# Transformer layer: normalised grouped causal attention with rotary embedding, then gated MLP

A Trainium2 kernel in raw Bass, and a series of changes to it. Each change is traced through the code, then its result is given.

The kernel runs one layer over 2048 tokens, held as 16 blocks of 128 and 4 chunks of 512, with each engine following its own instruction stream and hand-placed semaphores ordering them. `attention_plan` lists the attention work (scores "S", values "V", transposes "T", output projection "O", weight transposes "W"), and the tensor and vector engines walk that same list. "S", "T", "O" and "W" rotate through three two-bank PSUM pairs, with `SLOT` naming the pair and `FREED` the semaphore count of its previous user; value sums accumulate in banks 6 and 7. After each of a chunk's four passes the vector engine copies the sums to `yraw`, SP moves them by DMA into `ynum` and `yden`, `normalise` divides, and `out_projection` multiplies by `wo`. The gated MLP then runs per chunk on quantised weights, with GpSimd summing squares for the RMS scale.

## The inputs

The reference program's inputs, by name, type and shape:

~~~text
L0_attn_x: float32 [1, 2048, 256]
L0_attn_Wq: float32 [256, 256]
L0_attn_bq: float32 [256]
L0_attn_Wk: float32 [256, 64]
L0_attn_bk: float32 [64]
L0_attn_Wv: float32 [256, 64]
L0_attn_bv: float32 [64]
L0_attn_Wo: float32 [256, 256]
L0_attn_bo: float32 [256]
L0_attn_alpha: float32 [16]
L0_ffn_w_gate_up: float32 [2048, 256]
L0_ffn_w_proj: float32 [256, 1024]
~~~

## The kernel

This version passes the check below. Parts that the changes do not touch are left out, as marked.

~~~python
import concourse.bass as bass
from concourse import mybir
from contextlib import ExitStack
import numpy as np
T, C = 2048, 256
HEADS, GROUPS, D = 16, 4, 16
RATIO = HEADS // GROUPS
F = 4 * C
BLK = 128
NBLK = T // BLK
CH = 512
NCH = T // CH
BPC = CH // BLK
KV = GROUPS * D
QK = C + KV
QKV = C + 2 * KV
QKH = HEADS + GROUPS
PARTS = 6
SPLIT = PARTS * D
ROWS = SPLIT + 3
HSTR = 100
LAG = 2
PRING = 3
GW = 64
WPIECE = 512
WCOLS = (2 * F // 128) * C + (C // 128) * F
NPIECE = WCOLS // WPIECE
GU_PIECES = (2 * F // 128) * C // WPIECE
PIECE_PASS = [(2, 0), (2, 1), (2, 2)] + [(3, 0)] * 2 + [(3, 1)] * 2 + [(3, 2)] * 2 + [(3, 3)] * 3
BOUND_OK = 40.0
TURN_AHEAD = [[1], []] + [[2, 3]] + [[p + 1] for p in range(3, NBLK // 2 - 1)] + [[]]
def attention_plan():
    steps = [(c, i, sb) for c in range(NCH) for i in range(RATIO) for sb in range(BPC * (c + 1))]
    plan = [("T", 0, k) for k in range(5)] + [("R", 0)]
    first = {}
    for n, (c, i, sb) in enumerate(steps):
        first.setdefault(c, n)
    for n, (c, i, sb) in enumerate(steps):
        if n == first[c] and c > 0:
            plan.append(("R", c))
        plan.append(("S", n))
        if n >= LAG:
            plan.append(("V", n - LAG))
        if c + 1 < NCH:
            left = first[c + 1] - 1 - n
            if left < 5:
                plan.append(("T", c + 1, 4 - left))
        if c > 0 and n == first[c] + 8:
            plan.append(("O", c - 1))
        if c == NCH - 1 and n in (first[c] + 56, first[c] + 58, first[c] + 60):
            plan.append(("W", (n - first[c] - 56) // 2))
    for n in range(len(steps) - LAG, len(steps)):
        plan.append(("V", n))
    return steps, plan
def layer_kernel(nc, x_d, wq_d, bq_d, wk_d, bk_d, wv_d, bv_d, wo_d, bo_d, alpha_d, wgu_d, wp_d,
                 cos_d, sin_d, out_d):
    f32, bf16, f16, i32 = mybir.dt.float32, mybir.dt.bfloat16, mybir.dt.float16, mybir.dt.int32
    ALU, ACT, AX = mybir.AluOpType, mybir.ActivationFunctionType, mybir.AxisListType
    steps, plan = attention_plan()
    NSTEP = len(steps)
# ... lines 61 to 67 left out
    with ctx:
        def sb(name, shape, dt):
            return ctx.enter_context(nc.sbuf_tensor(name, shape, dt))
        def sem(name):
            return ctx.enter_context(nc.semaphore(name))
# ... lines 73 to 76 left out
        wo = sb("wo", [128, 2, C], f32)
        bqkv = sb("bqkv", [128, QKV], f32)
        bo = sb("bo", [128, C], f32)
        alpha = sb("alpha", [128, HEADS], f32)
# ... lines 81 to 114 left out
        nva = sb("nva", [128, BPC * QKH], f32)
        nvb = sb("nvb", [128, BPC * QKH], f32)
        nvy = sb("nvy", [128, BPC * QKH], f32)
        rstd = sb("rstd", [128, NBLK], f32)
        gsum = sb("gsum", [128, WPIECE // GW], f32)
# ... lines 120 to 125 left out
        NHT = F // 128
        HR = 6
        SS_BANK = 1
        DLAG = 4
# ... lines 130 to 132 left out
        pp = ctx.enter_context(nc.psum_tensor("pp", [128, 8, 512], f32))
        def pair(slot):
            return pp[:, 2 * slot:2 * slot + 2, :]
        def pair16(slot):
            return pair(slot).rearrange("p b t -> p (b t)").bitcast(bf16)
        def acc(i):
            return pp[:, 6 + i % 2, :]
        x_in = [sem(f"x_in{c}") for c in range(NCH)]
        wqkv_in, small_in, wo_in, w_in = sem("wqkv_in"), sem("small_in"), sem("wo_in"), sem("w_in")
        const_ready = sem("const_ready")
        pool_step = sem("pool_step")
        dve_step = sem("dve_step")
        rstd_ready = sem("rstd_ready")
        xn_ready = sem("xn_ready")
        xT_psum = sem("xT_psum")
        xT_ready = sem("xT_ready")
        xh_ready = sem("xh_ready")
        xl_ready = sem("xl_ready")
        qkv_psum = sem("qkv_psum")
        qkv_ready = sem("qkv_ready")
        v_ready = sem("v_ready")
        stack_ready = sem("stack_ready")
        turned = sem("turned")
        turned_out = sem("turned_out")
        scores_ready = sem("scores_ready")
        probs_ready = sem("probs_ready")
        masked = sem("masked")
        values_done = sem("values_done")
        acc_out = sem("acc_out")
        y_in = [sem("y_in0"), sem("y_in1")]
        y_ready = sem("y_ready")
        o_psum, o_out = sem("o_psum"), sem("o_out")
        xbo_ready = sem("xbo_ready")
        w_cast = sem("w_cast")
        w_quant = sem("w_quant")
        w_turned, w_turned_out = sem("w_turned"), sem("w_turned_out")
        rm_scores, rm_done = sem("rm_scores"), sem("rm_done")
        rm_turned, rm_turned_out = sem("rm_turned"), sem("rm_turned_out")
        rm_step, rm_written = sem("rm_step"), sem("rm_written")
        big_ready = sem("big_ready")
        gate_psum, up_psum = sem("gate_psum"), sem("up_psum")
        silu_ready, h_ready, h1_ready, res_ready, h2_ready, h3_ready = (
            sem(n) for n in ("silu_ready", "h_ready", "h1_ready", "res_ready", "h2_ready", "h3_ready"))
        sq_ready, ssum_ready, ss_psum = sem("sq_ready"), sem("ssum_ready"), sem("ss_psum")
        ss_out = sem("ss_out")
        down_done = sem("down_done")
        final_ready = sem("final_ready")
        out_done = sem("out_done")
        block = ctx.enter_context(nc.Block())
        ring = []
        users = []
        s_no = t_no = o_no = w_no = 0
        for e in plan:
            if e[0] == "S":
                for p in range(2):
                    users.append((("S", e[1], p), (probs_ready, 2 * e[1] + p + 1)))
            elif e[0] == "T":
                t_no += 1
                users.append((e, (turned_out, t_no)))
            elif e[0] == "O":
                o_no += 1
                users.append((e, (o_out, o_no)))
            elif e[0] == "W":
                w_no += 1
                users.append((e, (w_turned_out, w_no)))
        SLOT = {u: k % 3 for k, (u, _) in enumerate(users)}
        FREED = {u: (users[k - 3][1] if k >= 3 else None) for k, (u, _) in enumerate(users)}
        MASKED = {}
# ... lines 201 to 203 left out
        LASTV = {}
        for n, (c, i, s) in enumerate(steps):
            LASTV[(c, i)] = n
        NT = 5
        PIECES = {(c, i): [] for c in range(NCH) for i in range(RATIO)}
        for k in range(NPIECE):
            PIECES[PIECE_PASS[k]].append(k)
        def offset(n):
            c, _, s = steps[n]
            return max(0, (s - BPC * c) * BLK)
        @block.sync
        def _(sp):
            for c in range(NCH):
                sp.dma_start(x[:, BPC * c:BPC * (c + 1), :], x_v[:, BPC * c:BPC * (c + 1), :]).then_inc(x_in[c], 16)
            for u in range(2):
                for t in range(2):
                    i = 2 * t + u
                    sp.dma_start(wo[64 * u:64 * u + 64, t, :],
                                 wo_d.rearrange("(g i d) n -> i g d n", i=RATIO, d=D)[i]).then_inc(wo_in, 16)
            def load_weights(k):
                if k < GU_PIECES:
                    src = wgu_v[:, 2 * k:2 * k + 2, :]
                    dst = w32[:, :].rearrange("p (r c) -> p r c", c=C)
                else:
                    j = k - GU_PIECES
                    src = wp_v[:, j // 2, (j % 2) * WPIECE:(j % 2 + 1) * WPIECE]
                    dst = w32[:, :]
                sp.dma_start(dst, src).then_inc(w_in, 16)
            load_weights(0)
            for c in range(NCH):
                for i in range(RATIO):
                    for k in PIECES[(c, i)]:
                        if k + 1 < NPIECE:
                            sp.wait_ge(w_cast, k + 1)
                            load_weights(k + 1)
                    sp.wait_ge(acc_out, RATIO * c + i + 1)
                    if i == 0 and c:
                        sp.wait_ge(o_psum, c)
                    half = slice(64 * (i % 2), 64 * (i % 2) + 64)
                    sp.dma_start(ynum[half, i // 2, :], yraw[0:128:2, i % 2, :]).then_inc(y_in[i % 2], 16)
                    sp.dma_start(yden[half, i // 2, :], yraw[1:128:2, i % 2, :]).then_inc(y_in[i % 2], 16)
            for c in range(NCH):
                sp.wait_ge(final_ready, c + 1)
                sp.dma_start(out_v[:, BPC * c:BPC * (c + 1), :], x[:, BPC * c:BPC * (c + 1), :]).then_inc(out_done, 16)
            sp.wait_ge(out_done, 16 * NCH)
        @block.gpsimd
        def _(pool):
            steps_done = [0]
            def link(ins):
                steps_done[0] += 1
                ins.then_inc(pool_step, 1)
                pool.wait_ge(pool_step, steps_done[0])
            link(nc.gpsimd.memset(identf[:], 0.0))
            link(nc.gpsimd.affine_select(out=identf[:], in_=identf[:], compare_op=ALU.not_equal, fill=1.0, base=0,
                                         pattern=[[-1, 128]], channel_multiplier=1))
            nc.gpsimd.tensor_copy(identb[:], identf[:])
            link(nc.gpsimd.memset(upneg[:], 0.0))
            nc.gpsimd.affine_select(out=upneg[:], in_=upneg[:], compare_op=ALU.is_ge, fill=-3e38, base=0,
                                    pattern=[[-1, 128]], channel_multiplier=1)
            nc.gpsimd.memset(ones[:], 1.0)
            nc.gpsimd.memset(qs[:, :, HEADS:QKH, SPLIT:ROWS], 1.0)
            nc.gpsimd.memset(vst[:, :, :, 1:2 * D:2], 1.0).then_inc(const_ready, 1)
            for c in range(NCH):
                pool.wait_ge(rstd_ready, 1 if c == 0 else 2)
                for b in range(BPC * c, BPC * (c + 1)):
                    nc.gpsimd.tensor_scalar(xn[:, b, :], x[:, b, :], rstd[:, b:b + 1], nmr[:, b:b + 1],
                                            ALU.mult, ALU.add).then_inc(xn_ready, 1)
            pool.wait_ge(small_in, 16 * 7)
            for c in range(NCH):
                pool.wait_ge(qkv_ready, BPC * (c + 1))
                nc.gpsimd.tensor_tensor(
                    vst[:, BPC * c:BPC * (c + 1), :, 0:2 * D:2],
                    qkv_v[:, BPC * c:BPC * (c + 1), QK:QKV].rearrange("p n (g d) -> p n g d", g=GROUPS),
                    bqkv[:, None, QK:QKV].broadcast_to([128, BPC, KV]).rearrange("p n (g d) -> p n g d", g=GROUPS),
                    ALU.add).then_inc(v_ready, 1)
            for c in range(NCH):
                cols = slice(CH * c, CH * (c + 1))
                pool.wait_ge(xh_ready, CH // (2 * BLK) * (c + 1))
                nc.gpsimd.tensor_tensor(xl[:, :, cols], xT[:, :, cols], xh[:, :, cols], ALU.subtract).then_inc(xl_ready, 1)
            for n, (c, i, s) in enumerate(steps):
                if n in MASKED:
                    off = offset(n)
                    for p in range(2):
                        pool.wait_ge(probs_ready, 2 * n + p + 1)
                        v = probs_v[:, n % PRING, 2 * p:2 * p + 2, off:off + BLK]
                        nc.gpsimd.affine_select(out=v, in_=v, compare_op=ALU.is_ge, fill=0.0, base=0,
                                                pattern=[[0, 2], [1, BLK]], channel_multiplier=-1).then_inc(masked, 1)
                if s == BPC * c + BPC - 1 and i == 0:
                    nc.gpsimd.tensor_tensor(x[:, BPC * c:BPC * (c + 1), :], x[:, BPC * c:BPC * (c + 1), :],
                                            bo[:, None, :].broadcast_to([128, BPC, C]), ALU.add).then_inc(xbo_ready, 1)
            for n in range(NCH * NHT):
                c, ht = divmod(n, NHT)
                pool.wait_ge(sq_ready, n + 1)
                if ht == 0:
                    if c >= 2:
                        pool.wait_ge(ss_psum, c - 1)
                    nc.gpsimd.tensor_copy(ssum[:, c % 2, :], sq[:, n % 2, :]).then_inc(ssum_ready, 1)
                else:
                    pool.wait_ge(ssum_ready, n)
                    nc.gpsimd.tensor_tensor(ssum[:, c % 2, :], ssum[:, c % 2, :], sq[:, n % 2, :],
                                            ALU.add).then_inc(ssum_ready, 1)
        @block.scalar
        def _(act):
            act.dma_start(wqkv[:, :, 0:C], wq_d.rearrange("(a p) n -> p a n", p=128)).then_inc(wqkv_in, 16)
            act.dma_start(wqkv[:, :, C:QK], wk_d.rearrange("(a p) n -> p a n", p=128)).then_inc(wqkv_in, 16)
            act.dma_start(wqkv[:, :, QK:QKV], wv_d.rearrange("(a p) n -> p a n", p=128)).then_inc(wqkv_in, 16)
            for dst, src, w in ((bqkv[:, 0:C], bq_d, C), (bqkv[:, C:QK], bk_d, KV), (bqkv[:, QK:QKV], bv_d, KV),
                                (bo[:, :], bo_d, C), (alpha[:, :], alpha_d, HEADS)):
                act.dma_start(dst, src[None, :].broadcast_to([128, w])).then_inc(small_in, 16)
            act.dma_start(cost[:, :, :], cos_v).then_inc(small_in, 16)
            act.dma_start(sint[:, :, :], sin_v).then_inc(small_in, 16)
            def x_turned(pb):
                act.wait_ge(xT_psum, pb + 1)
                src = pp[:, pb % 2, :].rearrange("p (a t) -> p a t", a=2)
                cols = slice(2 * BLK * pb, 2 * BLK * (pb + 1))
                nc.scalar.copy(xT[:, :, cols], src).then_inc(xT_ready, 1)
                nc.scalar.copy(xh[:, :, cols], src).then_inc(xh_ready, 1)
            x_turned(0)
            for pb in range(NBLK // 2):
                for p in TURN_AHEAD[pb]:
                    x_turned(p)
                for b in (2 * pb, 2 * pb + 1):
                    act.wait_ge(qkv_psum, b + 1)
                    nc.scalar.copy(qkv_v[:, b, :], pp[:, 2 + b % 4, 0:QKV]).then_inc(qkv_ready, 1)
            for n in range(NSTEP):
                off = offset(n)
# ... lines 330 to 336 left out
            N = NCH * NHT
# ... lines 338 to 357 left out
        def _(dve):
            count = [0]
            def link(ins):
                count[0] += 1
                ins.then_inc(dve_step, 1)
                dve.wait_ge(dve_step, count[0])
            def rsqrt(y, v, a, b):
                link(nc.vector.tensor_single_scalar(b.bitcast(i32), v.bitcast(i32), 1, ALU.logical_shift_right))
                link(nc.vector.tensor_scalar(y.bitcast(i32), b.bitcast(i32), -1.0, float(0x5f3759df), ALU.mult, ALU.add))
                for _ in range(3):
                    link(nc.vector.tensor_tensor(a, y, y, ALU.mult))
                    link(nc.vector.scalar_tensor_tensor(out=b, in0=a, scalar=-0.5, in1=v, op0=ALU.mult, op1=ALU.mult))
                    link(nc.vector.scalar_tensor_tensor(out=y, in0=b, scalar=1.5, in1=y, op0=ALU.add, op1=ALU.mult))
            def statistics(b0, b1):
# ... lines 372 to 378 left out
                link(ins)
                link(nc.vector.tensor_scalar(n2[:, b0:b1], mv[:, b0:b1, 1], 1e-5, None, ALU.add))
                rsqrt(rstd[:, b0:b1], n2[:, b0:b1], nva[:, b0:b1], nvb[:, b0:b1])
                nc.vector.scalar_tensor_tensor(out=nmr[:, b0:b1], in0=mv[:, b0:b1, 0], scalar=-1.0, in1=rstd[:, b0:b1],
                                               op0=ALU.mult, op1=ALU.mult).then_inc(rstd_ready, 1)
            def guard():
                link(nc.vector.scalar_tensor_tensor(out=ash[:, :], in0=alpha[:, :], scalar=-1.0, in1=alpha[:, :],
                                                    op0=ALU.mult, op1=ALU.min))
                link(nc.vector.tensor_reduce(amax[:, :], ash[:, :], AX.X, ALU.min))
                nc.vector.tensor_scalar(bigf[:, :], amax[:, :], -BOUND_OK, None, ALU.is_lt).then_inc(big_ready, 1)
                nc.vector.memset(gsum[:, :], 0.0).then_inc(rm_done, 1)
                d = [qs[:, :, 0:HEADS, SPLIT + k] for k in range(3)]
                rest = nva[:, 0:BPC * HEADS].rearrange("p (n h) -> p n h", n=BPC)
                full = ash[:, None, :].broadcast_to([128, BPC, HEADS])
                link(nc.vector.tensor_copy(d[0], full))
                link(nc.vector.tensor_tensor(rest, full, d[0], ALU.subtract))
                link(nc.vector.tensor_copy(d[1], rest))
                link(nc.vector.tensor_tensor(d[2], rest, d[1], ALU.subtract))
            NH = BPC * QKH
            def heads(t):
                return t[:, :].rearrange("p (n h d) -> p n h d", n=BPC, d=D)
            def flat(t):
                return t[:, :].rearrange("p (h d) -> p h d", d=D)
            def rope_a(c):
                dve.wait_ge(qkv_ready, BPC * (c + 1))
                ra_n = ra[:, :].rearrange("p (n c) -> p n c", n=BPC)
                link(nc.vector.tensor_tensor(ra_n, qkv_v[:, BPC * c:BPC * (c + 1), 0:QK],
                                             bqkv[:, None, 0:QK].broadcast_to([128, BPC, QK]), ALU.add))
                link(nc.vector.tensor_tensor(rb[:, :], ra[:, :], ra[:, :], ALU.mult))
                link(nc.vector.tensor_reduce(n2[:, 0:NH], flat(rb), AX.X, ALU.add))
                link(nc.vector.tensor_scalar(nvy[:, :], n2[:, :], 1e-30, None, ALU.max))
                root = rb[:, 0:NH]
                rsqrt(root, nvy[:, :], nva[:, :], nvb[:, :])
                link(nc.vector.tensor_tensor(nva[:, :], n2[:, :], root, ALU.mult))
                link(nc.vector.tensor_scalar(nvb[:, :], nva[:, :], 1e-6, None, ALU.add))
                link(nc.vector.reciprocal(n2[:, :], nvb[:, :]))
                n2q = n2[:, :].rearrange("p (n h) -> p n h", n=BPC)[:, :, 0:HEADS]
                link(nc.vector.tensor_tensor(n2q, n2q, alpha[:, None, :].broadcast_to([128, BPC, HEADS]), ALU.mult))
                link(nc.vector.tensor_tensor(flat(ra), flat(ra), n2[:, :, None].broadcast_to([128, NH, D]), ALU.mult))
            def rope_b(c):
                b0 = BPC * c
                for tb in range(BPC):
                    sw = heads(ra)[:, tb].rearrange("p h (e o) -> p h e o", o=2)[:, :, :, ::-1]
                    ins = nc.vector.tensor_tensor(
                        heads(rb)[:, tb].rearrange("p h (e o) -> p h e o", o=2), sw,
                        sint[:, b0 + tb, :].rearrange("p (e o) -> p e o", o=2)[:, None, :, :].broadcast_to([128, QKH, D // 2, 2]),
                        ALU.mult)
                link(ins)
                link(nc.vector.tensor_tensor(heads(ra), heads(ra),
                                             cost[:, b0:b0 + BPC, None, :].broadcast_to([128, BPC, QKH, D]), ALU.mult))
                link(nc.vector.tensor_tensor(ra[:, :], ra[:, :], rb[:, :], ALU.add))
            def rope_c(c):
                if c:
                    dve.wait_ge(turned, NT * c)
                def slots(h0, h1, first, last, stride=1):
                    s = qs[:, :, h0:h1, 0:SPLIT].rearrange("p n h (s d) -> p n h s d", d=D)
                    return [s[:, :, :, k, :] for k in range(first, last + 1, stride)]
                val, rest = heads(ra), heads(rb)
                q, k = slice(0, HEADS), slice(HEADS, QKH)
                q1, q2, q3 = slots(0, HEADS, 0, 2), slots(0, HEADS, 3, 4), slots(0, HEADS, 5, 5)
                k1, k2, k3 = slots(HEADS, QKH, 1, 5, 2), slots(HEADS, QKH, 2, 4, 2), slots(HEADS, QKH, 0, 0)
                nc.vector.tensor_copy(q1[0], val[:, :, q, :])
                link(nc.vector.tensor_copy(k1[0], val[:, :, k, :]))
                nc.vector.tensor_tensor(rest[:, :, q, :], val[:, :, q, :], q1[0], ALU.subtract)
                link(nc.vector.tensor_tensor(rest[:, :, k, :], val[:, :, k, :], k1[0], ALU.subtract))
                nc.vector.tensor_copy(q2[0], rest[:, :, q, :])
                link(nc.vector.tensor_copy(k2[0], rest[:, :, k, :]))
                nc.vector.tensor_tensor(q3[0], rest[:, :, q, :], q2[0], ALU.subtract)
                nc.vector.tensor_tensor(k3[0], rest[:, :, k, :], k2[0], ALU.subtract)
                for d, s in ((q1[1], q1[0]), (q1[2], q1[0]), (q2[1], q2[0]), (k1[1], k1[0]), (k1[2], k1[0]), (k2[1], k2[0])):
                    ins = nc.vector.tensor_copy(d, s)
                ins.then_inc(stack_ready, 1)
            def turn_out(c, k, src):
                if k == 0:
                    return nc.vector.tensor_copy(
                        kst[0:ROWS, :, CH * c:CH * (c + 1)].rearrange("p g (n t) -> p n g t", n=BPC),
                        src[0:ROWS, :].rearrange("p (n g t) -> p n g t", n=BPC, g=GROUPS))
                tb = k - 1
                return nc.vector.tensor_copy(qst[0:ROWS, c % 2, :, BLK * tb:BLK * (tb + 1)],
                                             src[0:ROWS, :].rearrange("p (h t) -> p h t", h=HEADS))
            def quantise(k):
                G = WPIECE // GW
                dve.wait_ge(w_in, 16 * (k + 1))
                if k:
                    dve.wait_ge(w_quant, k)
                def g3(t):
                    return t.rearrange("p (g w) -> p g w", w=GW)
                nc.vector.tensor_copy(wb[:, :], w32[:, :]).then_inc(w_cast, 1)
                dve.wait_ge(w_cast, k + 1)
                link(nc.vector.tensor_reduce(gsum[:, :], g3(wb[:, :]), AX.X, ALU.add, apply_absolute_value=True))
                link(nc.vector.tensor_scalar(gsc[:, :], gsum[:, :], 1.0 / GW, None, ALU.mult))
                link(nc.vector.tensor_scalar(gsc[:, :], gsc[:, :], 1e-8, None, ALU.max))
                link(nc.vector.tensor_scalar(gthr[:, :], gsc[:, :], 257.0 / 512.0, None, ALU.mult))
                link(nc.vector.tensor_scalar(gthn[:, :], gthr[:, :], -1.0, None, ALU.mult))
                nc.vector.tensor_tensor(g3(wpos[:, :]), g3(wb[:, :]), gthr[:, :, None].broadcast_to([128, G, GW]), ALU.is_gt)
                link(nc.vector.tensor_tensor(g3(wneg[:, :]), g3(wb[:, :]), gthn[:, :, None].broadcast_to([128, G, GW]), ALU.is_lt))
                link(nc.vector.tensor_tensor(wpos[:, :], wpos[:, :], wneg[:, :], ALU.subtract))
                link(nc.vector.tensor_tensor(g3(wpos[:, :]), g3(wpos[:, :]), gsc[:, :, None].broadcast_to([128, G, GW]), ALU.mult))
                link(nc.vector.tensor_tensor(wneg[:, :], wpos[:, :], wb[:, :], ALU.subtract))
                nc.vector.tensor_tensor(wq[:, WPIECE * k:WPIECE * (k + 1)], wb[:, :], wneg[:, :], ALU.add).then_inc(w_quant, 1)
            def normalise(c):
                for k in range(2):
                    dve.wait_ge(y_in[k], 64 * (c + 1))
                link(nc.vector.reciprocal(yden[:, :, :], yden[:, :, :]))
                nc.vector.tensor_tensor(ynum[:, :, :], ynum[:, :, :], yden[:, :, :], ALU.mult).then_inc(y_ready, 1)
            def row_maxima(c):
                links = [2 if c == tb == 0 else 3 for tb in range(BPC)]
                links = [n + 4 for n in links]
                per_head = sum(links)
                before = sum(HEADS * sum((6 if cc == tb == 0 else 7) for tb in range(BPC)) for cc in range(c))
                base = c * HEADS * BPC
                m, parts = nva[:, 0:4], gsc[:, 0:3]
                with nc.vector.Fori(0, GROUPS) as g:
                    with nc.vector.Fori(0, RATIO) as i:
                        for tb in range(BPC):
                            width = CH * c + BLK * (tb + 1)
                            s = pp[:, 0:4, :].rearrange("p b t -> p (b t)")
                            done = [g * (RATIO * per_head) + i * per_head + (before + sum(links[0:tb]) + k + 1)
                                    for k in range(links[tb])]
                            def then(ins):
                                ins.then_inc(rm_step, 1)
                                dve.wait_ge(rm_step, done.pop(0))
                            dve.wait_ge(rm_scores, g * (RATIO * BPC) + i * BPC + (base + tb + 1))
                            then(nc.vector.tensor_tensor(rb[:, 0:BLK], s[:, width - BLK:width], upneg[:, :], ALU.add))
                            then(nc.vector.tensor_reduce(m[:, 0:1], rb[:, 0:BLK], AX.X, ALU.max, negate=True))
                            if width > BLK:
                                then(nc.vector.tensor_reduce(m[:, 1:2], s[:, 0:width - BLK], AX.X, ALU.max, negate=True))
                                nc.vector.tensor_tensor(m[:, 0:1], m[:, 0:1], m[:, 1:2], ALU.min).then_inc(rm_done, 1)
                            else:
                                nc.vector.tensor_copy(m[:, 2:3], m[:, 0:1]).then_inc(rm_done, 1)
                            dve.wait_ge(rm_done, g * (RATIO * BPC) + i * BPC + (base + tb + 2))
                            then(nc.vector.tensor_copy(parts[:, 0:1], m[:, 0:1]))
                            then(nc.vector.tensor_tensor(m[:, 1:2], m[:, 0:1], parts[:, 0:1], ALU.subtract))
                            then(nc.vector.tensor_copy(parts[:, 1:2], m[:, 1:2]))
                            then(nc.vector.tensor_tensor(parts[:, 2:3], m[:, 1:2], parts[:, 1:2], ALU.subtract))
                            nc.vector.tensor_copy(qs[:, tb, bass.ds(g * RATIO + i, 1), SPLIT:ROWS],
                                                  parts[:, None, :]).then_inc(rm_written, 1)
                            dve.wait_ge(rm_written, g * (RATIO * BPC) + i * BPC + (base + tb + 1))
                for tb in range(BPC):
                    dve.wait_ge(rm_turned, BPC * c + tb + 1)
                    turn_out(c, tb + 1, pair16(2)).then_inc(rm_turned_out, 1)
            def inverse_rms(c):
                dve.wait_ge(ss_psum, c + 1)
                msq, inv, a, b = n2[:, 0:BPC], nvy[:, 0:BPC], nva[:, 0:BPC], nvb[:, 0:BPC]
                nc.vector.tensor_scalar(msq, pp[:, SS_BANK, 0:BPC], 1.0 / F, float(np.finfo(np.float32).eps),
                                        ALU.mult, ALU.add).then_inc(ss_out, 1)
                dve.wait_ge(ss_out, c + 1)
                rsqrt(inv, msq, a, b)
            def final(c):
                dve.wait_ge(down_done, NHT * (c + 1))
                for tb in range(BPC):
                    xb = x[:, BPC * c + tb, :]
                    ins = nc.vector.scalar_tensor_tensor(out=xb, in0=pp[:, 4 + tb, 0:C], scalar=nvy[:, tb:tb + 1],
                                                         in1=xb, op0=ALU.mult, op1=ALU.add)
                ins.then_inc(final_ready, 1)
# ... lines 534 to 543 left out
            for e in plan:
                if e[0] == "T":
                    _, c, k = e
                    if c == 1 and k == 0:
                        dve.wait_ge(xl_ready, NCH)
                    t_no += 1
                    dve.wait_ge(turned, t_no)
                    turn_out(c, k, pair16(SLOT[e])).then_inc(turned_out, 1)
                elif e[0] == "R":
# ... lines 553 to 558 left out
                elif e[0] == "O":
                    c = e[1]
                    dve.wait_ge(xbo_ready, c + 1)
                    dve.wait_ge(o_psum, c + 1)
                    rows = x[:, BPC * c:BPC * (c + 1), :]
                    nc.vector.tensor_tensor(rows, pair(SLOT[e]).rearrange("p b (n c) -> p (b n) c", c=C), rows,
                                            ALU.add).then_inc(o_out, 1)
                elif e[0] == "W":
                    u = e[1]
                    dve.wait_ge(w_turned, u + 1)
                    src = pair16(SLOT[e])
                    if u < 2:
                        ins = nc.vector.tensor_copy(wguT[:, :, F * u:F * (u + 1)], src.rearrange("p (a h) -> p a h", a=2))
                    else:
                        ins = nc.vector.tensor_copy(wpT[:, :, :], src.rearrange("p (h c) -> p h c", c=C))
                    ins.then_inc(w_turned_out, 1)
                elif e[0] == "V":
                    n = e[1]
                    c, i, s = steps[n]
                    if c and i == 0 and s == 3:
                        normalise(c - 1)
                    if n == LASTV[(c, i)]:
                        dve.wait_ge(values_done, n + 1)
                        p = RATIO * c + i
                        if p >= 2:
                            dve.wait_ge(y_in[i % 2], 32 * (p // 2))
                        nc.vector.tensor_copy(yraw[:, i % 2, :], acc(i)).then_inc(acc_out, 1)
                        if c + 1 < NCH and i == 0:
                            rope_b(c + 1)
                        if c + 1 < NCH and i == 1:
                            rope_c(c + 1)
                        if i == RATIO - 1 and c + 2 < NCH:
                            rope_a(c + 2)
                        for k in PIECES.get((c, i + 1) if i < RATIO - 1 else (c + 1, 0), []):
                            quantise(k)
            normalise(NCH - 1)
            dve.wait_ge(o_psum, NCH)
            dve.wait_ge(xbo_ready, NCH)
            rows = x[:, BPC * (NCH - 1):NBLK, :]
            nc.vector.tensor_tensor(rows, pair(2).rearrange("p b (n c) -> p (b n) c", c=C), rows,
                                    ALU.add).then_inc(o_out, 1)
            N = NCH * NHT
            for n in range(N + 3):
                if n % NHT == 2 and n > NHT:
                    inverse_rms(n // NHT - 1)
                if n < N:
                    dve.wait_ge(silu_ready, n + 1)
                    dve.wait_ge(up_psum, n + 1)
# ... lines 607 to 609 left out
                    nc.vector.tensor_tensor(hbuf[:, n % 3, :], silu[:, n % 2, :], pp[:, 2 * (n % 2) + 1, :],
                                            ALU.mult).then_inc(h_ready, 1)
                if 1 <= n <= N:
                    m = n - 1
# ... lines 614 to 627 left out
        def _(pe):
            mm = nc.tensor.matmul
            def x_turn(pb):
                if pb >= 2:
                    pe.wait_ge(xh_ready, pb - 1)
                pe.wait_ge(xn_ready, 2 * pb + 2)
                for a in range(2):
                    for b in range(2):
                        ins = nc.tensor.transpose(pp[:, pb % 2, (2 * a + b) * BLK:(2 * a + b + 1) * BLK],
                                                  xn[:, 2 * pb + b, 128 * a:128 * (a + 1)], identf[:, :])
                ins.then_inc(xT_psum, 1)
# ... lines 639 to 641 left out
            for pb in range(NBLK // 2):
# ... lines 643 to 645 left out
                for b in (2 * pb, 2 * pb + 1):
                    if b >= 4:
                        pe.wait_ge(qkv_ready, b - 3)
                    for a in range(2):
                        ins = mm(pp[:, 2 + b % 4, 0:QKV], xT[:, a, BLK * b:BLK * (b + 1)], wqkv[:, a, :],
# ... lines 651 to 654 left out
            def turn(c, k, dst):
                for h in range(HEADS):
                    src = qs[:, h // GROUPS, HEADS + h % GROUPS, 0:ROWS] if k == 0 else qs[:, k - 1, h, 0:ROWS]
                    ins = nc.tensor.transpose(dst[0:ROWS, BLK * h:BLK * (h + 1)], src, identb[:, :])
                return ins
            def row_scores(c):
                base = c * HEADS * BPC
                with nc.tensor.Fori(0, GROUPS) as g:
                    with nc.tensor.Fori(0, RATIO) as i:
                        for tb in range(BPC):
                            width = CH * c + BLK * (tb + 1)
                            pe.wait_ge(rm_done, g * (RATIO * BPC) + i * BPC + (base + tb + 1))
                            for k in range(0, width, 512):
                                w = min(512, width - k)
                                ins = mm(pp[:, k // 512, 0:w],
                                         stacks[0:SPLIT, bass.ds((g * RATIO + i) * CH + ((c % 2) * HEADS * CH + BLK * tb), BLK)],
                                         stacks[0:SPLIT, bass.ds(g * T + (2 * HEADS * CH + k), w)],
                                         start=True, stop=True)
                            ins.then_inc(rm_scores, 1)
                pe.wait_ge(rm_written, base + HEADS * BPC)
                for tb in range(BPC):
                    if tb:
                        pe.wait_ge(rm_turned_out, BPC * c + tb)
                    turn(c, tb + 1, pair16(2)).then_inc(rm_turned, 1)
                pe.wait_ge(rm_turned_out, BPC * (c + 1))
            def out_projection(c, dst):
                pe.wait_ge(wo_in, 64)
                pe.wait_ge(y_ready, c + 1)
                for tb in range(BPC):
                    for t in range(2):
                        ins = mm(dst[:, tb // 2, C * (tb % 2):C * (tb % 2 + 1)], ynum[:, t, BLK * tb:BLK * (tb + 1)],
                                 wo[:, t, :], start=t == 0, stop=t == 1)
                ins.then_inc(o_psum, 1)
            pe.wait_ge(xh_ready, NBLK // 2)
            pe.wait_ge(qkv_ready, NBLK)
            for e in plan:
                kind = e[0]
                if kind in "TOW":
                    if FREED[e]:
                        pe.wait_ge(*FREED[e])
# ... lines 695 to 719 left out
                elif kind == "V":
# ... lines 721 to 723 left out
                    if s == 0:
                        if i == 0:
                            pe.wait_ge(v_ready, c + 1)
                        if RATIO * c + i >= 2:
                            pe.wait_ge(acc_out, RATIO * c + i - 1)
                    if n in MASKED:
                        pe.wait_ge(masked, MASKED[n])
# ... lines 731 to 754 left out
            def sum_squares(c):
                pe.wait_ge(ssum_ready, NHT * (c + 1))
                for tb in range(BPC):
                    ins = mm(pp[:, SS_BANK, tb:tb + 1], ssum[:, c % 2, BLK * tb:BLK * (tb + 1)], ones[:, :],
                             start=True, stop=True)
                ins.then_inc(ss_psum, 1)
# ... lines 761 to 777 left out
            def down(n):
                c, ht = divmod(n, NHT)
                if n == 0:
                    pe.wait_ge(acc_out, RATIO * NCH)
                    pe.wait_ge(o_out, NCH)
                elif ht == 0:
# ... lines 784 to 800 left out
_INS = ["x", "Wq", "bq", "Wk", "bk", "Wv", "bv", "Wo", "bo", "alpha"]
def _rope_tables(np):
    f32 = np.float32
    inv = f32(1) / np.power(f32(10000), np.arange(0, D, 2, dtype=f32) / f32(D))
    freq = np.arange(T, dtype=f32)[:, None] * inv[None, :]
    cos, sin = np.cos(freq).astype(f32), np.sin(freq).astype(f32)
    return np.repeat(cos, 2, axis=1), np.stack([-sin, sin], axis=-1).reshape(T, D)
def kernel(**inputs):
# ... lines 809 to 816 left out
    for name, a in [(n, inputs[n]) for n in names] + [("cos", cos), ("sin", sin)]:
        a = _np.ascontiguousarray(a)
        arrays[f"in_{name}_dram"] = a
        args.append(nc.dram_tensor(f"in_{name}_dram", a.shape, _mybir.dt.from_np(a.dtype), kind="ExternalInput").ap())
    out = nc.dram_tensor("out_0_dram", (1, T, C), _mybir.dt.float32, kind="ExternalOutput").ap()
# ... lines 822 to 825 left out
~~~

## The check

Each version is built for the chip and then run in the instruction-level simulator with its race detector on. The run must end, and the outputs must be finite and agree with the reference within bounds. A version can fail by a data race (a PSUM bank conflict among them), a semaphore race, a deadlock, NaN or inf, wrong values, a read of memory that it has not written, or a refusal by the build. The simulator fills memory that was never written with NaN and refuses most reads of bytes that still belong to an earlier tile.

## Change 1, to the kernel above

~~~diff
--- before.py
+++ after.py
@@ -45,7 +45,7 @@
             left = first[c + 1] - 1 - n
             if left < 5:
                 plan.append(("T", c + 1, 4 - left))
-        if c > 0 and n == first[c] + 8:
+        if c > 0 and n == first[c] + 15:
             plan.append(("O", c - 1))
         if c == NCH - 1 and n in (first[c] + 56, first[c] + 58, first[c] + 60):
             plan.append(("W", (n - first[c] - 56) // 2))
@@ -151,6 +151,7 @@
         qkv_psum = sem("qkv_psum")
         qkv_ready = sem("qkv_ready")
         v_ready = sem("v_ready")
+        qk_biased = sem("qk_biased")
         stack_ready = sem("stack_ready")
         turned = sem("turned")
         turned_out = sem("turned_out")
@@ -276,6 +277,10 @@
                     qkv_v[:, BPC * c:BPC * (c + 1), QK:QKV].rearrange("p n (g d) -> p n g d", g=GROUPS),
                     bqkv[:, None, QK:QKV].broadcast_to([128, BPC, KV]).rearrange("p n (g d) -> p n g d", g=GROUPS),
                     ALU.add).then_inc(v_ready, 1)
+            for c in range(1, NCH):
+                rows = qkv_v[:, BPC * c:BPC * (c + 1), 0:QK]
+                nc.gpsimd.tensor_tensor(rows, rows, bqkv[:, None, 0:QK].broadcast_to([128, BPC, QK]),
+                                        ALU.add).then_inc(qk_biased, 1)
             for c in range(NCH):
                 cols = slice(CH * c, CH * (c + 1))
                 pool.wait_ge(xh_ready, CH // (2 * BLK) * (c + 1))
@@ -400,12 +405,19 @@
             def flat(t):
                 return t[:, :].rearrange("p (h d) -> p h d", d=D)
             def rope_a(c):
-                dve.wait_ge(qkv_ready, BPC * (c + 1))
-                ra_n = ra[:, :].rearrange("p (n c) -> p n c", n=BPC)
-                link(nc.vector.tensor_tensor(ra_n, qkv_v[:, BPC * c:BPC * (c + 1), 0:QK],
-                                             bqkv[:, None, 0:QK].broadcast_to([128, BPC, QK]), ALU.add))
-                link(nc.vector.tensor_tensor(rb[:, :], ra[:, :], ra[:, :], ALU.mult))
-                link(nc.vector.tensor_reduce(n2[:, 0:NH], flat(rb), AX.X, ALU.add))
+                rows = qkv_v[:, BPC * c:BPC * (c + 1), 0:QK]
+                ra_n, rb_n = (t[:, :].rearrange("p (n c) -> p n c", n=BPC) for t in (ra, rb))
+                if c == 0:
+                    for b in range(BPC):
+                        dve.wait_ge(qkv_ready, b + 1)
+                        link(nc.vector.tensor_tensor(rows[:, b], rows[:, b], bqkv[:, 0:QK], ALU.add))
+                        link(nc.vector.tensor_tensor(rb_n[:, b], rows[:, b], rows[:, b], ALU.mult))
+                        link(nc.vector.tensor_reduce(n2[:, QKH * b:QKH * (b + 1)], flat(rb)[:, QKH * b:QKH * (b + 1)],
+                                                     AX.X, ALU.add))
+                else:
+                    dve.wait_ge(qk_biased, c)
+                    link(nc.vector.tensor_tensor(rb_n, rows, rows, ALU.mult))
+                    link(nc.vector.tensor_reduce(n2[:, 0:NH], flat(rb), AX.X, ALU.add))
                 link(nc.vector.tensor_scalar(nvy[:, :], n2[:, :], 1e-30, None, ALU.max))
                 root = rb[:, 0:NH]
                 rsqrt(root, nvy[:, :], nva[:, :], nvb[:, :])
@@ -414,7 +426,9 @@
                 link(nc.vector.reciprocal(n2[:, :], nvb[:, :]))
                 n2q = n2[:, :].rearrange("p (n h) -> p n h", n=BPC)[:, :, 0:HEADS]
                 link(nc.vector.tensor_tensor(n2q, n2q, alpha[:, None, :].broadcast_to([128, BPC, HEADS]), ALU.mult))
-                link(nc.vector.tensor_tensor(flat(ra), flat(ra), n2[:, :, None].broadcast_to([128, NH, D]), ALU.mult))
+                link(nc.vector.tensor_tensor(heads(ra), rows.rearrange("p n (h d) -> p n h d", d=D),
+                                             n2[:, :].rearrange("p (n h) -> p n h", n=BPC)[:, :, :, None].broadcast_to(
+                                                 [128, BPC, QKH, D]), ALU.mult))
             def rope_b(c):
                 b0 = BPC * c
                 for tb in range(BPC):
@@ -476,11 +490,11 @@
                 link(nc.vector.tensor_tensor(g3(wpos[:, :]), g3(wpos[:, :]), gsc[:, :, None].broadcast_to([128, G, GW]), ALU.mult))
                 link(nc.vector.tensor_tensor(wneg[:, :], wpos[:, :], wb[:, :], ALU.subtract))
                 nc.vector.tensor_tensor(wq[:, WPIECE * k:WPIECE * (k + 1)], wb[:, :], wneg[:, :], ALU.add).then_inc(w_quant, 1)
-            def normalise(c):
+            def normalise(c, t):
                 for k in range(2):
-                    dve.wait_ge(y_in[k], 64 * (c + 1))
-                link(nc.vector.reciprocal(yden[:, :, :], yden[:, :, :]))
-                nc.vector.tensor_tensor(ynum[:, :, :], ynum[:, :, :], yden[:, :, :], ALU.mult).then_inc(y_ready, 1)
+                    dve.wait_ge(y_in[k], 64 * c + 32 * (t + 1))
+                link(nc.vector.reciprocal(yden[:, t, :], yden[:, t, :]))
+                nc.vector.tensor_tensor(ynum[:, t, :], ynum[:, t, :], yden[:, t, :], ALU.mult).then_inc(y_ready, 1)
             def row_maxima(c):
                 links = [2 if c == tb == 0 else 3 for tb in range(BPC)]
                 links = [n + 4 for n in links]
@@ -575,8 +589,6 @@
                 elif e[0] == "V":
                     n = e[1]
                     c, i, s = steps[n]
-                    if c and i == 0 and s == 3:
-                        normalise(c - 1)
                     if n == LASTV[(c, i)]:
                         dve.wait_ge(values_done, n + 1)
                         p = RATIO * c + i
@@ -587,11 +599,14 @@
                             rope_b(c + 1)
                         if c + 1 < NCH and i == 1:
                             rope_c(c + 1)
+                        if i == 2:
+                            normalise(c, 0)
                         if i == RATIO - 1 and c + 2 < NCH:
                             rope_a(c + 2)
+                        if i == RATIO - 1:
+                            normalise(c, 1)
                         for k in PIECES.get((c, i + 1) if i < RATIO - 1 else (c + 1, 0), []):
                             quantise(k)
-            normalise(NCH - 1)
             dve.wait_ge(o_psum, NCH)
             dve.wait_ge(xbo_ready, NCH)
             rows = x[:, BPC * (NCH - 1):NBLK, :]
@@ -679,7 +694,7 @@
                 pe.wait_ge(rm_turned_out, BPC * (c + 1))
             def out_projection(c, dst):
                 pe.wait_ge(wo_in, 64)
-                pe.wait_ge(y_ready, c + 1)
+                pe.wait_ge(y_ready, 2 * (c + 1))
                 for tb in range(BPC):
                     for t in range(2):
                         ins = mm(dst[:, tb // 2, C * (tb % 2):C * (tb % 2 + 1)], ynum[:, t, BLK * tb:BLK * (tb + 1)],
~~~

The change has GpSimd add the query/key bias for chunks after the first, has `rope_a` work from `qkv_v`, splits `normalise` into halves, and moves "O" to step 15. Two things are to be checked: whether `qkv_v` rows get their bias exactly once before `rope_a` squares them, and whether the `y_in` and `y_ready` counts cover both halves before `out_projection` reads `ynum`.

`QK` is 320, so the new Pool loop adds to columns 0:320 of chunks 1, 2 and 3; the `vst` add reads columns 320:384. The loop stands behind the `vst` loop, whose last wait is `qkv_ready` 16, so every row has been copied in. Chunk 0 is biased in the `c == 0` branch, block `b` after `qkv_ready` `b + 1`, and `link` waits for each add before the square. For later chunks `dve.wait_ge(qk_biased, c)` waits for the c-th Pool add, which is chunk `c`'s. Each row gets one bias, ahead of its square.

Each pass adds 32 to `y_in[i % 2]`; passes 0 and 1 fill `ynum[:, 0, :]`, passes 2 and 3 `ynum[:, 1, :]`. The `yraw` copy of pass `p` waits for `32 * (p // 2)`, so passes sharing a semaphore never overlap, and `64 * c + 32 * (t + 1)` on both semaphores covers half `t` exactly.

Each half adds one to `y_ready`, so `2 * (c + 1)` means both are done. Chunk 0's second half follows V step 15, ahead of "O" at step 31; that `o_psum` releases the refill which `normalise(1, 0)` needs at V step 39.

Verdict: it passes the check.

Result: the version passed the check.

## Change 2, to the kernel above

~~~diff
--- before.py
+++ after.py
@@ -679,7 +679,7 @@
                 pe.wait_ge(rm_turned_out, BPC * (c + 1))
             def out_projection(c, dst):
                 pe.wait_ge(wo_in, 64)
-                pe.wait_ge(y_ready, c + 1)
+                pe.wait_ge(y_ready, 2 * (c + 1))
                 for tb in range(BPC):
                     for t in range(2):
                         ins = mm(dst[:, tb // 2, C * (tb % 2):C * (tb % 2 + 1)], ynum[:, t, BLK * tb:BLK * (tb + 1)],
~~~

The change raises the `y_ready` count that `out_projection` waits for from `c + 1` to `2 * (c + 1)`. Two things are to be checked: whether the `normalise` calls that can run before each `out_projection(c)` bring `y_ready` to that count, and whether the sync engine's wait on `o_psum` before refilling `ynum` and `yden` can be met under the new wait.

`normalise(c)` adds one to `y_ready`, and the vector engine calls it for chunk `c - 1` at the V step with `i == 0 and s == 3` of chunk `c`. `first[1]` is 16 and `first[2]` is 48, so `normalise(0)` belongs to V step 19 and `normalise(1)` to V step 51. The "O" entry of chunk 0 stands at step 24. Ahead of `out_projection(0)` `y_ready` can get no further than 1, and the wait asks for 2.

The `o_psum` increment comes from that projection's last matmul, so `o_psum` stays 0. The vector engine, at the same "O" entry, stops at `dve.wait_ge(o_psum, c + 1)`, which asks for 1. `normalise(1)` is behind that wait in its queue, so `y_ready` cannot reach 2.

SP cannot help. For chunk 1 it first needs `acc_out` 5, from the copy at V step 23, which the plan lists after "O"; then it needs `o_psum` 1 as well. Without that refill, `y_in` could not reach the 128 that `normalise(1)` requires. The circle is closed and the run cannot end.

Verdict: it deadlocks.

Result: the version deadlocked.

~~~text
DeadlockException: Deadlock detected!
simulate(): machine quiescent with 55 timeline(s) still parked — deadlock:
  core 0 I-2474: parked on SemWait { wait: SyncWait { sync_type: semaphore, id: 131, ant_name: Some("o_psum"), wait_mode: sem_ge_imm, wait_value: Some(1), wait_reg: None }, receive_overhead_ns: 7 }
  core 0 I-2476: parked on DeviceAcquire { device: Engine { engine: DVE, component: WAIT_STAGE }, role: OTHER, parts: DeviceParts { mask: 65535, mode: 0 } }
  core 0 I-280: parked on SemWait { wait: SyncWait { sync_type: semaphore, id: 124, ant_name: Some("probs_ready"), wait_mode: sem_ge_imm, wait_value: Some(57), wait_reg: None }, receive_overhead_ns: 35 }
  core 0 I-282: parked on DeviceAcquire { device: Engine { engine: Pool, component: WAIT_STAGE }, role: OTHER, parts: DeviceParts { mask: 65535, mode: 0 } }
[cut]
~~~

## Change 3, on top of change 1

~~~diff
--- before.py
+++ after.py
@@ -45,7 +45,7 @@
             left = first[c + 1] - 1 - n
             if left < 5:
                 plan.append(("T", c + 1, 4 - left))
-        if c > 0 and n == first[c] + 15:
+        if c > 0 and n == first[c] + 8:
             plan.append(("O", c - 1))
         if c == NCH - 1 and n in (first[c] + 56, first[c] + 58, first[c] + 60):
             plan.append(("W", (n - first[c] - 56) // 2))
~~~

The change moves the "O" entry for chunk `c - 1` in `attention_plan` from step `first[c] + 15` to step `first[c] + 8`. Two things are to be checked: whether both `normalise` halves of chunk `c - 1` come before that entry in the vector engine's order, and whether `SLOT` and `FREED` give the moved entry a PSUM pair whose previous user has finished.

In the vector engine's walk, `normalise(c, 0)` follows the last V step of pass 2 and `normalise(c, 1)` that of pass 3. Chunk `c - 1` ends at step `first[c] - 1`, and `LAG` is 2, so its last V entry is listed at iteration `first[c] + 1`. "O" now stands at `first[c] + 8`, seven iterations later. The second half waits for `64 * c` on both `y_in` semaphores, which needs `acc_out` `RATIO * c`, incremented earlier by the same engine, and SP's waits on `o_psum` `c - 1` and `w_cast`, which earlier entries meet. `y_ready` therefore reaches the `2 * c` that `out_projection(c - 1)` awaits without needing that projection.

`SLOT` and `FREED` are computed from the plan itself. Ahead of "O" of chunk 0 stand 10 "T" users and 25 "S" steps of two users each, so it is user 60 and takes slot 0. User 57 is the second half of step 23, and the tensor engine waits for its `probs_ready` 48. User 63, the first half of step 26, is next on slot 0 and waits for `o_out` 1, which the vector engine raises after reading the pair. No pair is overwritten before its reader finishes.

Verdict: it passes the check.

Result: the version passed the check.

## Change 4, on top of change 1

~~~diff
--- before.py
+++ after.py
@@ -426,9 +426,7 @@
                 link(nc.vector.reciprocal(n2[:, :], nvb[:, :]))
                 n2q = n2[:, :].rearrange("p (n h) -> p n h", n=BPC)[:, :, 0:HEADS]
                 link(nc.vector.tensor_tensor(n2q, n2q, alpha[:, None, :].broadcast_to([128, BPC, HEADS]), ALU.mult))
-                link(nc.vector.tensor_tensor(heads(ra), rows.rearrange("p n (h d) -> p n h d", d=D),
-                                             n2[:, :].rearrange("p (n h) -> p n h", n=BPC)[:, :, :, None].broadcast_to(
-                                                 [128, BPC, QKH, D]), ALU.mult))
+                link(nc.vector.tensor_tensor(flat(ra), flat(ra), n2[:, :, None].broadcast_to([128, NH, D]), ALU.mult))
             def rope_b(c):
                 b0 = BPC * c
                 for tb in range(BPC):
~~~

The change makes the last multiply of `rope_a` read `flat(ra)` instead of `rows`, with the scale `n2` broadcast over the flattened heads. Two things are to be checked: whether `ra` holds the biased queries and keys of chunk `c` when that multiply reads it, and whether `n2[:, :, None]` pairs each scale with the block and head it was computed for.

In the version it starts from, `rope_a` adds the bias in place: for chunk 0 into `rows[:, b]`, a view of `qkv_v`, and for later chunks GpSimd does so before `qk_biased`. The squares go to `rb_n` and their sums to `n2`; `root` lies in `rb`, and the scale is worked out in `nva`, `nvb`, `nvy` and `n2`. `ra_n` is only made as a view; no instruction of `rope_a` writes through it. The sole write to `ra` there is the output of the last multiply, which now also takes `flat(ra)` as its input. `rope_b` and `rope_c` work on what that multiply leaves.

At the first call the multiply therefore reads `ra` before the queries and keys have ever been put there. That is a read of unwritten memory.

The pairing at the second place holds: `flat(ra)` has 80 heads numbered `20 * b + h`, and `n2` keeps block `b`'s sums in columns `QKH * b:QKH * (b + 1)`, with `QKH` 20. The scales are right, but they multiply a buffer without data.

Verdict: it reads memory that it has not written, or goes out of bounds.

Result: the version read memory that it had not written, or went out of bounds.

~~~text
RuntimeError: Attempt to read data for sbuf tensor ra (id: 24) accessed memory that's uninitialized
~~~
